# A change to a kernel

A Trainium2 kernel in Tile for eight cores. Each change is traced through the code before it is run; then its result is given, and at the end why.

## The inputs

From the reference program:

~~~python
kernel_name = 'mk_flamingo_gated_d1_seqx_r2_dc914b'
~~~

The reference program's inputs, by name, type and shape, before any split over the cores:

~~~text
x: bfloat16 [4, 2048, 512]
ctx_768: bfloat16 [4, 154, 384]
g_xattn: bfloat16 [1]
g_ffn: bfloat16 [1]
L0_xattn_Wq: bfloat16 [512, 1024]
L0_xattn_Wk: bfloat16 [384, 1024]
L0_xattn_Wv: bfloat16 [384, 1024]
L0_xattn_Wo: bfloat16 [1024, 512]
L0_xattn_bo: bfloat16 [512]
L0_ffn_router_w: bfloat16 [512, 8]
L0_ffn_w1: bfloat16 [8, 512, 2048]
L0_ffn_w2: bfloat16 [8, 2048, 512]
~~~

## The kernel

This version passes the check below. Parts that the changes do not touch are left out, as marked.

~~~python
from contextlib import ExitStack
from concourse import mybir, bass
ALU = mybir.AluOpType
ACT = mybir.ActivationFunctionType
AX = mybir.AxisListType
ENG = mybir.EngineType
BF = mybir.dt.bfloat16
F32 = mybir.dt.float32
I32 = mybir.dt.int32
PSUM = bass.MemoryType.PSUM
NT = 8
D = 512
H = 16
KEYS = 154
REM = KEYS - 128
TE = 4
RW = 516
GROUPS = [list(range(8))]
REACH = 60.0
def input_shard_spec():
    eight = ("core_a", "core_b", "hbm")
    return {
        "x": (("core_a", "core_b"), "hbm", None),
        "ctx_768": (("core_a", "core_b"), None, None),
        "L0_ffn_w1": (eight, None, None),
        "L0_ffn_w2": (eight, None, None),
    }
def kernel(tc, ins, outs):
    with tc.manual_schedule():
        _body(tc, ins, outs)
def _body(tc, ins, outs):
    nc = tc.nc
    x = ins["x"][:].rearrange("b s d -> (b s) d")
    ctx = ins["ctx_768"][:].rearrange("b s d -> (b s) d")
    wq, wk, wv, wo = (ins["L0_xattn_W" + c][:] for c in "qkvo")
    bo = ins["L0_xattn_bo"][:]
    rw = ins["L0_ffn_router_w"][:]
    w1 = ins["L0_ffn_w1"][:].rearrange("e d f -> (e d) f")
    w2 = ins["L0_ffn_w2"][:].rearrange("e f d -> (e f) d")
    out = outs[0][:].rearrange("b s d -> (b s) d")
    ag = nc.dram_tensor("ag_rows", [NT * 8 * 128, RW], BF)
    agt = ag[:].rearrange("(t r p) d -> p r t d", t=NT, r=8)
    es = ExitStack()
    const = es.enter_context(tc.tile_pool(name="const", bufs=1))
    work = es.enter_context(tc.tile_pool(name="work", bufs=2))
    early_cm = tc.tile_pool(name="early", bufs=1)
    early = early_cm.__enter__()
    pick_e = const.tile([128, 8, TE], BF, name="pick_e")
    pick_l = const.tile([128, 8, NT - TE], BF, name="pick_l")
    xt = early.tile([128, NT, D], BF, name="xt")
    ctx_s = early.tile([128, 2, 384], BF, name="ctx_s")
    wk_s = early.tile([128, 3, 1024], BF, name="wk_s")
    wq_s = early.tile([128, 4, 1024], BF, name="wq_s")
    wv_s = early.tile([128, 3, 1024], BF, name="wv_s")
    gx = early.tile([128, 2], BF, name="gx")
    bo_s = early.tile([128, D], BF, name="bo_s")
    rw_s = early.tile([128, 4, 8], BF, name="rw_s")
    wo_s = const.tile([128, 8, D], BF, name="wo_s")
    w1_s = const.tile([128, 4, 2048], BF, name="w1_s")
    w2_s = const.tile([128, 16, D], BF, name="w2_s")
    xv = x.rearrange("(t p) d -> p t d", p=128)
    wqv = wq.rearrange("(k p) n -> p k n", p=128)
    nc.scalar.preload_act_table_set("natural_log_exp_and_others")
    diff = early.tile([128, 128], BF, name="diff")
    nc.gpsimd.iota(diff[:], pattern=[[1, 128]], base=0, channel_multiplier=-1,
                   allow_small_or_imprecise_dtypes=True)
    nc.sync.dma_start(out=ctx_s[:, 0], in_=ctx[0:128])
    nc.scalar.dma_start(out=xt[:, 0:2], in_=xv[:, 0:2])
    nc.sync.dma_start(out=ctx_s[0:REM, 1], in_=ctx[128:KEYS])
    nc.sync.dma_start(out=wk_s[:], in_=wk.rearrange("(k p) n -> p k n", p=128))
    nc.sync.dma_start(out=xt[:, 2:4], in_=xv[:, 2:4])
    nc.sync.dma_start(out=wq_s[:, :, 0:512], in_=wqv[:, :, 0:512])
    nc.sync.dma_start(out=wq_s[:, :, 512:1024], in_=wqv[:, :, 512:1024])
    nc.sync.dma_start(out=xt[:, 4:8], in_=xv[:, 4:8])
    nc.sync.dma_start(out=wv_s[:], in_=wv.rearrange("(k p) n -> p k n", p=128))
    nc.sync.dma_start(out=wo_s[:], in_=wo.rearrange("(k p) n -> p k n", p=128))
    nc.sync.dma_start(out=w1_s[:], in_=w1.rearrange("(k p) f -> p k f", p=128))
    nc.sync.dma_start(out=w2_s[:], in_=w2.rearrange("(k p) d -> p k d", p=128))
    eps = const.tile([128, 1], F32, name="eps")
    nc.gpsimd.memset(eps[:], 1e-5)
    ident = const.tile([128, 128], BF, name="ident")
    nc.vector.tensor_scalar(ident[:], diff[:], 0.0, None, ALU.is_equal)
    kr = const.tile([128, 8, 64], BF, name="kr")
    nc.gpsimd.memset(kr[:], 0.0)
    nc.gpsimd.dma_start(out=gx[:, 0:1], in_=ins["g_xattn"][:].rearrange("(o f) -> o f", o=1).to_broadcast([128, 1]))
    nc.gpsimd.dma_start(out=gx[:, 1:2], in_=ins["g_ffn"][:].rearrange("(o f) -> o f", o=1).to_broadcast([128, 1]))
    nc.gpsimd.dma_start(out=bo_s[:], in_=bo.rearrange("(o d) -> o d", o=1).to_broadcast([128, D]))
    nc.gpsimd.dma_start(out=rw_s[:], in_=rw.rearrange("(k p) e -> p k e", p=128))
    ones = const.tile([128, 128], BF, name="ones")
    nc.gpsimd.memset(ones[:], 1.0)
    vr = const.tile([128, 4, 4, 65], BF, name="vr")
    nc.gpsimd.memset(vr[:], 0.0)
    for j in range(4):
        nc.gpsimd.memset(vr[32 * j:32 * j + REM, :, j, 64:65], 1.0)
    vm = const.tile([128, H, 65], BF, name="vm")
    nc.gpsimd.memset(vm[:, :, 64:65], 1.0)
    halves = early.tile([128, 2], BF, name="halves")
    nc.gpsimd.memset(halves[:], 0.0)
    nc.gpsimd.memset(halves[0:64, 0:1], 1.0)
    nc.gpsimd.memset(halves[64:128, 1:2], 1.0)
    big = early.tile([128, 2], BF, name="big")
    nc.gpsimd.memset(big[:], 0.0)
    nmt = const.tile([128, NT * 128], BF, name="nmt")
    nc.gpsimd.memset(nmt[:], 0.0)
    bo_t = early.tile([128, D], F32, name="bo_t")
    ht = early.tile([128, 4, NT * 128], BF, name="ht")
    xb = const.tile([128, NT, D], F32, name="xb")
    qt = const.tile([128, 8, NT * 128], BF, name="qt")
    kt = const.tile([128, 8, KEYS], BF, name="kt")
    ctxt = early.tile([128, 3, KEYS], BF, name="ctxt")
    x1 = [const.tile([128, D], BF, name=f"x1_{t}") for t in range(NT)]
    auxb = const.tile([128, NT, 4], BF, name="auxb")
    pick = const.tile([128, NT], BF, name="pick")
    mk_e = const.tile([128, 8, NT], BF, name="mk_e")
    nc.gpsimd.memset(mk_e[:], 0.0)
    es1 = ExitStack()
    cc = es1.enter_context(tc.collective(replica_groups=GROUPS, shared_outs=[ag[:], pick_e[:], pick_l[:]], sems=4))
    s_pick, s_row = (cc.sems[0], cc.sems[1]), (cc.sems[2], cc.sems[3])
    def rstd_of(mv, rstd, tag):
        n = mv.shape[1]
        ln = work.tile([128, n, 1], F32, name="ln", tag="ln" + tag)
        nc.scalar.activation(ln[:], mv[:, :, 1:2], ACT.Ln, bias=eps[:])
        nc.scalar.activation(rstd, ln[:], ACT.Exp, scale=-0.5)
    def moments(src, mv, tag):
        st = work.tile([128, 6], F32, name="st", tag="st" + tag, bufs=4)
        nc.vector.bn_stats(st[:], src)
        nc.vector.bn_aggr(mv, st[:])
    psa = ExitStack()
    ps1 = psa.enter_context(tc.tile_pool(name="ps_one", bufs=2, space=PSUM))
    pss = psa.enter_context(tc.tile_pool(name="ps_s", bufs=2, space=PSUM))
    pst = psa.enter_context(tc.tile_pool(name="ps_st", bufs=2, space=PSUM))
    mv1 = early.tile([128, NT, 2], F32, name="mv1")
    rs1 = early.tile([128, NT, 1], F32, name="rs1")
    hbs = {}
    def norm_stats(t0):
        for t in range(t0, t0 + 2):
            moments(xt[:, t], mv1[:, t], "a")
        rstd_of(mv1[:, t0:t0 + 2], rs1[:, t0:t0 + 2], "a")
    def norm_apply(t):
        hb = early.tile([128, D], BF, name="hb", bufs=4)
        nc.vector.tensor_scalar(hb[:], xt[:, t], mv1[:, t, 0:1], rs1[:, t], ALU.subtract, ALU.mult)
        hbs[t] = hb
    def norm_turn(t):
        tp = ps1.tile([128, 4, 128], BF, name="tp", tag="one")
        for k in range(4):
            nc.tensor.transpose(tp[:, k], hbs[t][:, k * 128:(k + 1) * 128], ident[:])
        nc.vector.tensor_copy(ht[:, :, t * 128:(t + 1) * 128], tp[:])
    def queries(ch, m, copy):
        qp = ps1.tile([128, D], F32, name="qp", tag="one")
        for k in range(4):
            nc.tensor.matmul(qp[:], lhsT=wq_s[:, k, m * 128:(m + 1) * 128],
                             rhs=ht[:, k, ch * 512:(ch + 1) * 512], start=(k == 0), stop=(k == 3))
        copy(qt[:, m, ch * 512:(ch + 1) * 512], qp[:])
    def keys(m0, n):
        kp = pst.tile([128, n, KEYS], F32, name="kp", tag="st")
        for m in range(m0, m0 + n):
            for k in range(3):
                nc.tensor.matmul(kp[:, m - m0], lhsT=wk_s[:, k, m * 128:(m + 1) * 128], rhs=ctxt[:, k],
                                 start=(k == 0), stop=(k == 2))
        nc.scalar.copy(kt[:, m0:m0 + n], kp[:])
        nc.gpsimd.tensor_copy(kr[0:64, m0:m0 + n, 0:REM], kt[0:64, m0:m0 + n, 128:KEYS])
        nc.gpsimd.tensor_copy(kr[64:128, m0:m0 + n, 32:32 + REM], kt[64:128, m0:m0 + n, 128:KEYS])
    def vals(c):
        vp = pst.tile([128, 2, D], F32, name="vp", tag="st")
        for k in range(3):
            nc.tensor.matmul(vp[:, 0], lhsT=ctxt[:, k, 0:128], rhs=wv_s[:, k, c * 512:(c + 1) * 512],
                             start=(k == 0), stop=(k == 2))
        for k in range(3):
            for j in range(4):
                nc.tensor.matmul(vp[32 * j:32 * j + REM, 1], lhsT=ctxt[:, k, 128:KEYS],
                                 rhs=wv_s[:, k, c * 512:(c + 1) * 512], start=(k == 0), stop=(k == 2),
                                 tile_position=(0, 32 * j))
        nc.scalar.copy(vm[:, 8 * c:8 * c + 8, 0:64], vp[:, 0].rearrange("p (h d) -> p h d", d=64))
        for j in range(4):
            nc.scalar.copy(
                vr[32 * j:32 * j + REM, 2 * c:2 * c + 2, j, 0:64],
                vp[32 * j:32 * j + REM, 1].rearrange("p (g j d) -> p g j d", g=2, j=4)[:, :, j])
    gram = pss.tile([128, 8, 64], F32, name="gram", tag="sp")
    gs = early.tile([128, 8, 64], BF, name="gs")
    ku = early.tile([128, 8, KEYS], BF, name="ku")
    def gram_of(m):
        for k in range(4):
            for b in range(2):
                w = wq_s[:, k, (2 * m + b) * 64:(2 * m + b + 1) * 64]
                nc.tensor.matmul(gram[64 * b:64 * b + 64, m], lhsT=w, rhs=w, start=(k == 0), stop=(k == 3))
    def gram_keys(m0, n):
        up = pst.tile([128, n, KEYS], F32, name="up", tag="st")
        for m in range(m0, m0 + n):
            for b in range(2):
                r = slice(64 * b, 64 * b + 64)
                nc.tensor.matmul(up[r, m - m0], lhsT=gs[r, m], rhs=kt[r, m], start=True, stop=True)
        nc.vector.tensor_tensor(ku[:, m0:m0 + n], up[:], kt[:, m0:m0 + n], ALU.mult)
    def lengths():
        sq = pst.tile([128, 2, 8, 2], F32, name="sq", tag="st")
        for m in range(8):
            nc.tensor.matmul(sq[:, 0, m], lhsT=ku[:, m, 0:128], rhs=halves[:], start=True, stop=True)
            nc.tensor.matmul(sq[0:REM, 1, m], lhsT=ku[:, m, 128:KEYS], rhs=halves[:], start=True, stop=True)
        nc.vector.tensor_reduce(big[:, 0:1], sq[:, 0].rearrange("p m b -> p (m b)"), AX.X, ALU.max)
        nc.vector.tensor_reduce(big[0:REM, 1:2], sq[0:REM, 1].rearrange("p m b -> p (m b)"), AX.X, ALU.max)
    wide = const.tile([1, 1], I32, name="wide")
    def compare():
        bt = pst.tile([1, 2, 128], BF, name="bt", tag="st")
        for i in range(2):
            nc.tensor.transpose(bt[:, i], big[:, i:i + 1], ident[:])
        top = early.tile([1, 1], F32, name="top")
        nc.vector.tensor_reduce(top[:], bt[:].rearrange("o i p -> o (i p)"), AX.X, ALU.max)
        nc.vector.tensor_single_scalar(wide[:], top[:], (REACH * 8.0) ** 2 / D, op=ALU.is_ge)
    norm_stats(0)
    for k in range(3):
        cp = ps1.tile([128, KEYS], BF, name="cp", tag="one")
        nc.tensor.transpose(cp[:, 0:128], ctx_s[:, 0, k * 128:(k + 1) * 128], ident[:])
        nc.tensor.transpose(cp[:, 128:KEYS], ctx_s[0:REM, 1, k * 128:(k + 1) * 128], ident[0:REM, 0:REM])
        nc.vector.tensor_copy(ctxt[:, k], cp[:])
    norm_apply(0)
    norm_apply(1)
    keys(0, 3)
    norm_turn(0)
    norm_turn(1)
    norm_stats(2)
    keys(3, 3)
    norm_apply(2)
    norm_apply(3)
    keys(6, 2)
    norm_turn(2)
    norm_turn(3)
    queries(0, 0, nc.scalar.copy)
    queries(0, 1, nc.scalar.copy)
    norm_stats(4)
    for m in range(4):
        gram_of(m)
    queries(0, 2, nc.scalar.copy)
    queries(0, 3, nc.scalar.copy)
    norm_apply(4)
    norm_apply(5)
    for m in range(4, 8):
        gram_of(m)
    nc.scalar.copy(gs[:], gram[:])
    queries(0, 4, nc.scalar.copy)
    norm_stats(6)
    queries(0, 5, nc.scalar.copy)
    gram_keys(0, 3)
    norm_turn(4)
    norm_apply(6)
    norm_apply(7)
    gram_keys(3, 3)
    queries(0, 6, nc.scalar.copy)
    gram_keys(6, 2)
    norm_turn(5)
    queries(0, 7, nc.scalar.copy)
    lengths()
    norm_turn(6)
    norm_turn(7)
    vals(0)
    compare()
    flag = nc.values_load(wide[:], engines=[ENG.PE, ENG.DVE], min_val=0, max_val=1)
    vals(1)
    slot_f = const.tile([128, 768], F32, name="slot_f")
    slot_b = const.tile([64, 256], BF, name="slot_b")
    slotp = const.tile([128, NT], F32, name="slotp")
    erev = const.tile([128, 4, 8], F32, name="erev")
# ... lines 261 to 268 left out
    ci = const.tile([128, 4], I32, name="ci")
    nc.gpsimd.iota(ci[:, 0:1], pattern=[[0, 1]], base=0, channel_multiplier=1)
    sel_m = const.tile([128, 8, 128], BF, name="sel_m")
    nc.gpsimd.tensor_scalar(
        sel_m[0:64], ident[0:64, 0:16:2].unsqueeze(2).to_broadcast([64, 8, 128]), -1.0, None, ALU.mult)
    nc.gpsimd.tensor_scalar(
        sel_m[64:128], ident[64:128, 65:80:2].unsqueeze(2).to_broadcast([64, 8, 128]), -1.0, None, ALU.mult)
    sel_r = const.tile([128, 8, 2, 32], BF, name="sel_r")
    nc.gpsimd.memset(sel_r[:], 0.0)
    nc.gpsimd.tensor_scalar(
        sel_r[0:64, :, :, 0:REM],
        ident[0:64, 0:16].rearrange("p (a b) -> p a b", b=2).unsqueeze(3).to_broadcast([64, 8, 2, REM]),
        -1.0, None, ALU.mult)
    nm = const.tile([128, 128], BF, name="nm")
    def row_max(t):
        tsl = slice(t * 128, (t + 1) * 128)
        nc.vector.memset(nm[:], 0.0)
        for h0, n in ((0, 6), (6, 6), (12, 4)):
            sp = pst.tile([128, 2, 512], F32, name="sp", tag="st")
            for i in range(n):
                h = h0 + i
                b, j = i % 2, i // 2
                r = 64 * (h % 2)
                nc.tensor.matmul(sp[:, b, j * KEYS:(j + 1) * KEYS], lhsT=qt[r:r + 64, h // 2, tsl],
                                 rhs=kt[r:r + 64, h // 2], start=True, stop=True)
            nc.vector.tensor_reduce(
                nm[:, h0:h0 + n].rearrange("p (j b) -> p b j", b=2),
                sp[:, :, 0:(n // 2) * KEYS].rearrange("p b (j s) -> p b j s", s=KEYS),
                AX.X, ALU.max)
        nc.vector.tensor_copy(nm[:, 64:80], nm[:, 0:16])
        np_ = ps1.tile([128, 128], BF, name="np_", tag="one")
        nc.tensor.transpose(np_[:], nm[:], ident[:])
        nc.vector.tensor_copy(nmt[:, tsl], np_[:])
    def guard(ch):
        with tc.If(flag > 0):
            for t in range(4 * ch, 4 * ch + 4):
                row_max(t)
    pt = [[None] * 8, [None] * 8]
    pr = [[None] * 2, [None] * 2]
    pools = {}
    def probs(ch, j):
        csl = slice(ch * 512, (ch + 1) * 512)
        sp = pst.tile([128, 2, 512], F32, name="stp", tag="st")
        for b in range(2):
            r = 64 * b
            nc.tensor.matmul(sp[:, b], lhsT=kt[r:r + 64, j, 0:128], rhs=qt[r:r + 64, j, csl],
                             start=True, stop=False)
        for b in range(2):
# ... lines 317 to 319 left out
        p = pools["att"].tile([128, 2, 512], BF, name="pt", bufs=16)
        nc.scalar.activation(p[:], sp[:], ACT.Exp, scale=0.125)
        pt[ch][j] = p
    def probs_rem(ch, gg):
        csl = slice(ch * 512, (ch + 1) * 512)
        sp = pst.tile([128, 2, 512], F32, name="srp", tag="st")
        for i in range(2):
            for b in range(2):
                pair = 2 * (2 * gg + i) + b
                nc.tensor.matmul(sp[64 * b:64 * b + 64, i], lhsT=kr[:, pair], rhs=qt[:, pair, csl],
                                 start=True, stop=False)
            for b in range(2):
# ... lines 332 to 334 left out
        p = pools["att"].tile([128, 2, 512], BF, name="pr", bufs=4)
        nc.scalar.activation(p[:], sp[:], ACT.Exp, scale=0.125)
        pr[ch][gg] = p
    o_sb, ots, x1ts, sts = {}, {}, {}, {}
    def values(t, pool, tag, g0, n):
        ch = t // 4
        lsl = slice((t % 4) * 128, (t % 4 + 1) * 128)
        if g0 == 0:
            o_sb[t] = pools["att"].tile([128, H, 64], BF, name="o_s", bufs=2)
        av = pool.tile([128, n, 512], F32, name="av", tag=tag)
        for i in range(n):
            g = g0 + i
            nc.tensor.matmul(av[:, i, 0:260], lhsT=pr[ch][g // 2][:, g % 2, lsl],
                             rhs=vr[:, g].rearrange("p j d -> p (j d)"), start=True, stop=False,
                             skip_group_check=True)
# ... lines 350 to 354 left out
        rec = work.tile([128, n, 4, 1], F32, name="rec")
# ... lines 356 to 359 left out
    def turn(t, op_):
        for m in range(8):
            nc.tensor.transpose(op_[:, m], o_sb[t][:, 2 * m:2 * m + 2].rearrange("p h d -> p (h d)"), ident[:])
        ot = pools["att"].tile([128, 8, 128], BF, name="ot", bufs=2)
        nc.scalar.copy(ot[:], op_[:])
        ots[t] = ot
    def project(t, hook=lambda m: None):
        wp = ps1.tile([128, D], F32, name="wp", tag="one")
        for m in range(8):
            nc.tensor.matmul(wp[:], lhsT=ots[t][:, m], rhs=wo_s[:, m], start=(m == 0), stop=(m == 7))
            hook(m)
        nc.vector.scalar_tensor_tensor(x1[t][:], wp[:], tg[:, 0:1], xb[:, t], ALU.mult, ALU.add)
    row_inc = [0, 0]
    def send_row(t):
        row_inc[t >= TE] += cc.remote_dma_broadcast_einops(
            agt[:, :, t, 0:D], x1[t][:], remote_sem=s_row[t >= TE], repeat="R p f -> S p R f")
    def spread(t):
        moments(x1[t][:], mv2[:, t], "b")
    def scale(t):
        rstd_of(mv2[:, t:t + 1], aux[:, t:t + 1, 2:3], "b")
    mv2 = const.tile([128, NT, 2], F32, name="mv2")
    aux = const.tile([128, NT, 4], F32, name="aux")
    lg = const.tile([128, NT, 8], F32, name="lg")
    nc.gpsimd.memset(auxb[:], 0.0)
    def turn_x1(t, xp):
        for k in range(4):
            nc.tensor.transpose(xp[:, k], x1[t][:, k * 128:(k + 1) * 128], ident[:])
        x1t = pools["att"].tile([128, 4, 128], BF, name="x1t", bufs=2)
        nc.scalar.copy(x1t[:], xp[:])
        x1ts[t] = x1t
    def route(t):
        lp = ps1.tile([128, 8], F32, name="lp", tag="one")
        for q in range(8):
            nc.tensor.matmul(lp[:], lhsT=x1ts[t][:, q % 4], rhs=rwh[:, q // 4, q % 4],
                             start=(q == 0), stop=(q == 7))
        nc.vector.tensor_scalar(lg[:, t], lp[:], aux[:, t, 2:3], None, ALU.mult)
    def choose(t0, n, pick_in, sem):
        ts = slice(t0, t0 + n)
        lm = work.tile([128, n, 1], F32, name="lm")
        nc.vector.tensor_reduce(lm[:], lg[:, ts], AX.X, ALU.max)
        ld = work.tile([128, n, 8], F32, name="ld")
        nc.vector.tensor_tensor(ld[:], lg[:, ts], lm[:].to_broadcast([128, n, 8]), ALU.subtract)
        eq = work.tile([128, n, 8], F32, name="eq")
        nc.vector.scalar_tensor_tensor(eq[:], ld[:], 0.0, erev[:, 0:n], ALU.is_ge, ALU.mult)
        nc.vector.tensor_reduce(pick[:, ts].unsqueeze(2), eq[:], AX.X, ALU.max)
        ex = work.tile([128, n, 8], F32, name="ex")
        nc.scalar.activation(ex[:], ld[:], ACT.Exp)
        inc = cc.remote_dma_broadcast_einops(
            pick_in[:], pick[:, ts], remote_sem=sem, repeat="R p f -> S p R f")
        sm = work.tile([128, n, 1], F32, name="sm")
        nc.vector.tensor_reduce(sm[:], ex[:], AX.X, ALU.add)
        nc.vector.reciprocal(sm[:], sm[:])
        nc.vector.tensor_copy(auxb[:, ts, 1:2], mv2[:, ts, 0:1])
        nc.vector.tensor_copy(auxb[:, ts, 2:3], aux[:, ts, 2:3])
        nc.vector.tensor_scalar(auxb[:, ts, 0:1], sm[:], tg[:, 1:2], None, ALU.mult)
        return inc
    def send_aux(t0, n):
        row_inc[t0 >= TE] += cc.remote_dma_broadcast_einops(
            agt[:, :, t0:t0 + n, D:RW], auxb[:, t0:t0 + n], remote_sem=s_row[t0 >= TE],
            repeat="R p t f -> S p R t f")
    guard(0)
    tg = const.tile([128, 2], F32, name="tg")
    att_cm = tc.tile_pool(name="att", bufs=2, side="right")
    pools["att"] = att_cm.__enter__()
    def small_consts():
# ... lines 425 to 434 left out
        rm = pss.tile([128, 8], F32, name="rm", tag="sp")
        for k in range(4):
            nc.tensor.matmul(rm[:], lhsT=ones[:], rhs=rw_s[:, k], start=(k == 0), stop=(k == 3))
        rmean = work.tile([128, 8], F32, name="rmean", bufs=1)
        nc.vector.tensor_scalar(rmean[:], rm[:], 1.0 / D, None, ALU.mult)
        rwc = work.tile([128, 4, 8], F32, name="rwc", bufs=1)
# ... lines 441 to 453 left out
        cf = const.tile([128, 4], F32, name="cf")
# ... lines 455 to 458 left out
    rwh = const.tile([128, 2, 4, 8], BF, name="rwh")
    uinc = const.tile([128, 128], BF, name="uinc")
    uexc = const.tile([128, 128], BF, name="uexc")
    sup = const.tile([128, 128], BF, name="sup")
    step = const.tile([128, 128], BF, name="step")
    wcol = const.tile([128, 2], BF, name="wcol")
# ... lines 465 to 473 left out
    mine = const.tile([128, 1], F32, name="mine")
    nc.vector.tensor_copy(mine[:], erev[:, 0, bass.ds(pid, 1)])
    is_mine = const.tile([128, 8], F32, name="is_mine")
    nc.vector.tensor_scalar(is_mine[:], erev[:, 0], mine[:], None, ALU.is_equal)
    is_prior = const.tile([128, 8], F32, name="is_prior")
# ... lines 479 to 482 left out
    def one(name, shape, dtype):
        return ps1.tile(shape, dtype, name=name, tag="one")
    def side(name, shape, dtype):
        return pss.tile(shape, dtype, name=name, tag="sp")
    dw = pss.tile([128, 2], F32, name="dw", tag="sp")
# ... lines 488 to 490 left out
    late = es.enter_context(tc.tile_pool(name="late", bufs=2, reuse_waits="tile"))
    def find(mk, cols, tag, n, order, compare_slots, places, got):
        tot = side("tot", [cols, 1], F32)
        nc.tensor.matmul(tot[:], lhsT=mk, rhs=ones[:, 0:1], start=True, stop=True)
        tots = late.tile([cols, 1], BF, name="tots" + tag, bufs=1)
        nc.vector.tensor_copy(tots[:], tot[:])
        dmk = late.tile([128, cols], BF, name="dmk" + tag, bufs=1)
# ... lines 498 to 506 left out
        col = late.tile([cols, 1], F32, name="col" + tag, bufs=1)
        nc.vector.tensor_copy(col[:], cps[:, 0:1])
        wsb = late.tile([cols, 131], BF, name="wsb" + tag, bufs=1)
        nc.vector.tensor_copy(wsb[:, 128:129], cps[:, 1:2])
        nc.vector.tensor_copy(wsb[:, 129:131], wcol[0:cols])
        past = late.tile([cols, n * 128], BF, name="past" + tag, bufs=1)
        compare_slots(past, col)
        nc.vector.tensor_copy(wsb[:, 0:128], wps[:])
        cnt = late.tile([128, n], F32, name="cnt" + tag, bufs=1)
        idx = late.tile([128, 2, n], F32, name="idx" + tag, bufs=1)
        got["idx"] = idx
        for a in order:
# ... lines 519 to 523 left out
            sl = late.tile([128, 2, 1], F32, name="sl", bufs=2)
            nc.vector.tensor_tensor(sl[:], places[:, a:a + 2].unsqueeze(2), gps[:, :, 128:129], ALU.subtract)
            for u in range(2):
                junk = late.tile([128, 128], BF, name="junk")
# ... lines 528 to 533 left out
            got[a] = True
    def fetch(rows, idx, n):
        nc.gpsimd.indirect_dma_start(
            out=rows, out_offset=None, in_=ag[0:n], in_offset=bass.IndirectOffsetOnAxis(ap=idx, axis=0))
    def place(rows, idx):
        ins_ = nc.gpsimd.indirect_dma_start(
            out=out, out_offset=bass.IndirectOffsetOnAxis(ap=idx, axis=0), in_=rows, in_offset=None)
        tc.declare_no_dep(ins_.ins, group="scatter", reason="tokens are distinct")
        tc.add_to_no_dep_group("scatter", ins_.ins)
    xg = [late.tile([128, RW], BF, name=f"xg{a}", bufs=1) for a in range(NT)]
    res = [late.tile([128, RW], BF, name=f"res{a}", bufs=1) for a in range(2)]
    early_find = {}
    early_rows = late.tile([128, 2], I32, name="early_rows", bufs=1)
    def find_early():
        nc.vector.tensor_scalar(mk_e[:, :, 0:TE], pick_e[:], mine[:], None, ALU.is_equal)
        yield
        def compare_slots(past, col):
            nc.vector.tensor_scalar(past[:], slot_b[:], col[:], None, ALU.is_ge)
        yield from find(mk_e[:].rearrange("p r t -> p (r t)"), 64, "a", 2, (0,), compare_slots, slotp, early_find)
        nc.vector.tensor_single_scalar(early_rows[:], early_find["idx"][:, 0], TE * 1024.0 - 1.0, op=ALU.min)
    for t in range(4):
# ... lines 555 to 562 left out
        if t >= 1:
            project(t - 1)
            send_row(t - 1)
        turn(t, one("op_", [128, 8, 128], BF))
        if t >= 2:
            turn_x1(t - 2, one("xp", [128, 4, 128], BF))
            spread(t - 2)
            scale(t - 2)
    probs_rem(1, 0)
    project(3)
# ... lines 573 to 577 left out
    def find_some(m):
        if m in (2, 5):
            next(finding)
    for t in range(4, NT):
        values(t, pst, "st", 0, 2)
        turn_x1(t - 2, side("xp", [128, 4, 128], BF))
        scale(t - 2)
        if t == 6:
            cc.wait_inc(s_pick[0], p_inc, acquire=[pick_e[:]])
            next(finding)
        values(t, pst, "st", 2, 2)
        route(t - 2)
        if t == 5:
            p_inc = choose(0, TE, pick_e, s_pick[0])
            send_aux(0, TE)
        if t > 4:
            project(t - 1, find_some if t == 6 else lambda m: None)
        if t == 5:
            send_row(4)
        turn(t, side("op_", [128, 8, 128], BF))
        spread(t - 1)
        if t == 6:
            for _ in finding:
                pass
            cc.wait_inc(s_row[0], row_inc[0], acquire=[ag[0:TE * 1024]])
            for a in range(2):
                fetch(xg[a][:], early_rows[:, a:a + 1], TE * 1024)
    send_row(5)
    turn_x1(6, side("xp", [128, 4, 128], BF))
    scale(6)
    prepared = {}
    def prepare(a, src, tag=""):
        aux = late.tile([128, 4], F32, name="auxg" + tag, bufs=3)
        nc.vector.tensor_copy(aux[:], src[:, D:RW])
        hb = late.tile([128, D], BF, name="hb2" + tag)
        nc.vector.tensor_scalar(hb[:], src[:, 0:D], aux[:, 1:2], aux[:, 2:3], ALU.subtract, ALU.mult)
        prepared[a] = (aux, hb)
    def turn_h(a, copy=nc.vector.tensor_copy, tag=""):
        aux, hb = prepared[a]
        tp = side("tp2", [128, 4, 128], BF)
        for k in range(4):
            nc.tensor.transpose(tp[:, k], hb[:, k * 128:(k + 1) * 128], ident[:])
        h2 = late.tile([128, 4, 128], BF, name="h2" + tag)
        copy(h2[:], tp[:])
        prepared[a] = (aux, h2)
    yps = {}
    def up(a, hook, gl=None):
        _, h2 = prepared[a]
        if gl is None:
            gl = late.tile([128, 16, 128], BF, name="gl")
        for f8 in range(2):
            hp = pst.tile([128, 8, 128], F32, name="hp", tag="st")
            for f in range(8):
                for k in range(4):
                    nc.tensor.matmul(hp[:, f], lhsT=w1_s[:, k, (8 * f8 + f) * 128:(8 * f8 + f + 1) * 128],
                                     rhs=h2[:, k], start=(k == 0), stop=(k == 3))
                hook(8 * f8 + f)
            nc.scalar.activation(gl[:, 8 * f8:8 * f8 + 8], hp[:], ACT.Gelu_apprx_tanh)
        return gl
    def down(gl, yp, hook):
        for f in range(16):
            nc.tensor.matmul(yp[:], lhsT=gl[:, f], rhs=w2_s[:, f], start=(f == 0), stop=(f == 15))
            hook(16 + f)
    def idle(i):
        pass
    late_cc = {}
    def last_tokens(i):
        if i == 2:
            turn_x1(7, side("xp", [128, 4, 128], BF))
            scale(7)
        if i == 5:
            route(7)
            late_cc["pick"] = choose(TE, NT - TE, pick_l, s_pick[1])
            nc.scalar.preload_act_table_set("gelu_apprx_tanh_and_others")
            send_row(6)
            send_row(7)
            send_aux(TE, NT - TE)
        if i == 6:
            next(filling)
        if i == 9:
            next(filling)
        if i == 11:
            prepare(1, xg[1])
            turn_h(1)
    c0 = late.tile([128, 1], F32, name="c0", bufs=1)
    chosen = late.tile([128, 64], BF, name="chosen", bufs=1)
    kept = late.tile([128, NT], F32, name="kept", bufs=1)
    wrong = late.tile([1, 1], I32, name="wrong", bufs=1)
    mk = late.tile([128, 128], BF, name="mk", bufs=1)
    i_inc = []
    def fill():
        tots_e = early_find["tots"]
        mke = mk_e[:].rearrange("p r t -> p (r t)")
        cp0 = side("cp0", [128, 1], F32)
        nc.tensor.matmul(cp0[:], lhsT=ones[0:64], rhs=tots_e[:], start=True, stop=True)
        nc.vector.tensor_single_scalar(c0[:], cp0[:], 256.0, op=ALU.min)
        bef_e = late.tile([64, 64], BF, name="bef_e", bufs=1)
        nc.vector.tensor_tensor(bef_e[:], uexc[0:64, 0:64], tots_e[:].to_broadcast([64, 64]), ALU.mult)
        ohx4 = late.tile([128, 8, NT, 8], BF, name="ohx", bufs=1)
        ev = erev[:, 0].unsqueeze(1).unsqueeze(1)
        nc.vector.tensor_tensor(ohx4[:, :, 0:TE], pick_e[:].unsqueeze(3).to_broadcast([128, 8, TE, 8]),
                                ev.to_broadcast([128, 8, TE, 8]), ALU.is_equal)
        yield
        rank_e = side("rank_e", [128, 64], F32)
        nc.tensor.matmul(rank_e[:], lhsT=uinc[:], rhs=mke, start=True, stop=False)
        nc.tensor.matmul(rank_e[:], lhsT=ones[0:64], rhs=bef_e[:], start=False, stop=True)
        nc.vector.scalar_tensor_tensor(chosen[:], rank_e[:], 256.5, mke, ALU.is_le, ALU.mult)
        yield
        nc.vector.tensor_tensor(ohx4[:, :, TE:NT], pick_l[:].unsqueeze(3).to_broadcast([128, 8, NT - TE, 8]),
                                ev.to_broadcast([128, 8, NT - TE, 8]), ALU.is_equal)
        ohx = ohx4[:].rearrange("p r t e -> p (r t) e")
        yield
        tot = side("tot", [64, 8], F32)
        for e in range(8):
            nc.tensor.matmul(tot[:, e:e + 1], lhsT=ohx[:, :, e], rhs=ones[:, 0:1], start=True, stop=True)
        tots = late.tile([64, 8], BF, name="tots", bufs=1)
        nc.vector.tensor_copy(tots[:], tot[:])
        before = late.tile([64, 64, 8], BF, name="before", bufs=1)
        nc.vector.tensor_tensor(before[:], uexc[0:64, 0:64].unsqueeze(2).to_broadcast([64, 64, 8]),
                                tots[:].unsqueeze(1).to_broadcast([64, 64, 8]), ALU.mult)
        yield
        num = side("num", [128, 8], F32)
        nc.tensor.matmul(num[:], lhsT=ones[0:64], rhs=tots[:], start=True, stop=True)
        pos = side("pos", [128, 512], F32)
        nc.tensor.matmul(pos[:], lhsT=uinc[:], rhs=ohx.rearrange("p c e -> p (c e)"), start=True, stop=False)
        nc.tensor.matmul(pos[:], lhsT=ones[0:64], rhs=before[:].rearrange("p c e -> p (c e)"),
                         start=False, stop=True)
        free = late.tile([128, 8], F32, name="free", bufs=1)
        nc.vector.tensor_scalar(free[:], num[:], -1.0, 1024.0, ALU.mult, ALU.add)
        own4 = late.tile([128, 8, NT], BF, name="own", bufs=1)
        nc.vector.tensor_scalar(own4[:, :, TE:NT], pick_l[:], mine[:], None, ALU.is_equal)
        nc.vector.tensor_copy(own4[:, :, 0:TE], mk_e[:, :, 0:TE])
        own = own4[:].rearrange("p r t -> p (r t)")
        over = late.tile([128, 64, 8], BF, name="over", bufs=1)
        nc.vector.scalar_tensor_tensor(over[:], pos[:].rearrange("p (c e) -> p c e", e=8), 1024.5, ohx,
                                       ALU.is_ge, ALU.mult)
        junk9 = late.tile([128, 8], F32, name="junk9")
        first = late.tile([128, 1], F32, name="first", bufs=1)
        nc.vector.scalar_tensor_tensor(junk9[:], free[:], 0.0, is_prior[:], ALU.max, ALU.mult, accum_out=first[:])
        last = late.tile([128, 1], F32, name="last", bufs=1)
        junk7 = late.tile([128, 8], F32, name="junk7")
        nc.vector.scalar_tensor_tensor(junk7[:], free[:], 0.0, is_mine[:], ALU.max, ALU.mult, accum_out=last[:])
        dm = late.tile([128, 64], BF, name="dm", bufs=1)
        nc.vector.tensor_reduce(dm[:], over[:], AX.X, ALU.max)
        n_mine = late.tile([128, 1], F32, name="n_mine", bufs=1)
        nc.vector.tensor_scalar(n_mine[:], last[:], -1.0, 1024.0, ALU.mult, ALU.add)
        nc.vector.tensor_tensor(last[:], last[:], first[:], ALU.add)
        junk6 = late.tile([128, 64], BF, name="junk6")
        kc = late.tile([128, 1], BF, name="kc", bufs=1)
        nc.vector.scalar_tensor_tensor(junk6[:], dm[:], 0.5, chosen[:], ALU.is_lt, ALU.mult, accum_out=kc[:])
        yield
        dt = side("dt", [128, 2], F32)
        nc.tensor.matmul(dt[0:64, 0:1], lhsT=dm[:], rhs=ones[:, 0:1], start=True, stop=True)
        nc.tensor.matmul(dt[:, 1:2], lhsT=ones[:], rhs=kc[:], start=True, stop=True)
        dts = late.tile([64, 1], F32, name="dts", bufs=1)
        nc.vector.scalar_tensor_tensor(own, dm[:], 0.5, own, ALU.is_lt, ALU.mult)
        nc.vector.tensor_copy(dts[:], dt[0:64, 0:1])
        bad = late.tile([128, 1], F32, name="bad", bufs=1)
        nc.vector.tensor_scalar(bad[:], dt[:, 1:2], n_mine[:], -768.5, ALU.subtract, ALU.is_lt)
        db = late.tile([64, 64], BF, name="db", bufs=1)
        nc.vector.tensor_scalar(db[:], uexc[0:64, 0:64], dts[:], None, ALU.mult)
        nok = late.tile([128, 1], F32, name="nok", bufs=1)
        nc.vector.tensor_single_scalar(nok[:], bad[:], 1.0, op=ALU.subtract)
        yield
        rank = side("rank", [128, 64], F32)
        nc.tensor.matmul(rank[:], lhsT=uinc[:], rhs=dm[:], start=True, stop=False)
        nc.tensor.matmul(rank[:], lhsT=ones[0:64], rhs=db[:], start=False, stop=True)
        nc.vector.scalar_tensor_tensor(mk[:, 0:64], chosen[:], nok[:], own, ALU.mult, ALU.add)
        c0n = late.tile([128, 1], F32, name="c0n", bufs=1)
        nc.vector.tensor_tensor(c0n[:], c0[:], nok[:], ALU.mult)
        after = late.tile([128, 64], BF, name="after", bufs=1)
        nc.vector.scalar_tensor_tensor(after[:], rank[:], first[:], dm[:], ALU.is_gt, ALU.mult)
        nc.vector.tensor_copy(wrong[:], bad[0:1])
        nc.vector.scalar_tensor_tensor(mk[:, 64:128], rank[:], last[:], after[:], ALU.is_le, ALU.mult)
        places = late.tile([128, NT], F32, name="places", bufs=1)
        sel = late.tile([128, 1, 2], F32, name="sel", bufs=1)
        def compare_slots(past, col):
            nc.vector.tensor_scalar(past[:, 256:1024], slot_f[:], col[:], None, ALU.is_ge)
            col2 = late.tile([128, 1], F32, name="col2", bufs=1)
            nc.vector.tensor_scalar(col2[:], col[:], c0n[:], 768.0, ALU.subtract, ALU.subtract)
            nc.vector.tensor_copy(places[:, 2:NT], slotp[:, 0:6])
            nc.vector.tensor_scalar(past[:, 0:256], slot_f[:, 0:256], col2[:], None, ALU.is_ge)
# ... lines 760 to 762 left out
        rows = late.tile([128, NT], I32, name="rows", bufs=1)
        next(finder)
        yield
        next(finder)
        nc.vector.tensor_scalar(places[:, 0:2], slotp[:, 0:2], c0n[:], 768.0, ALU.add, ALU.add)
        nc.vector.tensor_scalar(sel[:, 0], slotp[:, 0:2], c0n[:], 0.0, ALU.add, ALU.is_lt)
        yield
        next(finder)
        idx = full["idx"]
        nc.vector.tensor_copy(rows[:, 2:4], idx[:, 0, 2:4])
        fetch(xg[2][:], rows[:, 2:3], 8192)
        yield
        next(finder)
        de = late.tile([128, 2, 2], F32, name="de", bufs=1)
        nc.vector.tensor_tensor(de[:], early_find["idx"][:], idx[:, :, 0:2], ALU.subtract)
        nc.vector.tensor_tensor(de[:], de[:], sel[:].to_broadcast([128, 2, 2]), ALU.mult)
        nc.vector.tensor_tensor(idx[:, :, 0:2], idx[:, :, 0:2], de[:], ALU.add)
        nc.vector.tensor_copy(rows[:, 0:2], idx[:, 0, 0:2])
        fetch(res[0][:], rows[:, 0:1], 8192)
        fetch(res[1][:], rows[:, 1:2], 8192)
        fetch(xg[3][:], rows[:, 3:4], 8192)
        yield
        next(finder)
        nc.vector.tensor_scalar(kept[:, 0:2], slotp[:, 0:2], 768.0, n_mine[:], ALU.add, ALU.is_lt)
        nc.vector.tensor_tensor(kept[:, 0:2], kept[:, 0:2], sel[:, 0], ALU.max)
        yield
        next(finder, None)
        tidx = late.tile([128, NT], I32, name="tidx", bufs=1)
        nc.vector.tensor_copy(tidx[:], idx[:, 1])
        i_inc.append(cc.remote_dma_broadcast_einops(
            ridx[:], tidx[:], remote_sem=s_idx, repeat="R p f -> S p R f"))
        nc.vector.tensor_copy(rows[:, 4:NT], idx[:, 0, 4:NT])
        nc.vector.tensor_tensor(n_mine[:], n_mine[:], c0n[:], ALU.add)
        nc.vector.tensor_scalar(kept[:, 2:NT], slotp[:, 0:6], n_mine[:], None, ALU.is_lt)
        for a in range(4, NT):
            fetch(xg[a][:], rows[:, a:a + 1], 8192)
    filling = fill()
    prepare(0, xg[0])
    project(7)
    route(6)
    turn_h(0, nc.scalar.copy)
    spread(7)
    gl = up(0, last_tokens)
    cc.wait_inc(s_pick[1], late_cc["pick"], acquire=[pick_l[:]])
    cc.wait_inc(s_row[1], row_inc[1], acquire=[ag[TE * 1024:]])
    es1.close()
    att_cm.__exit__(None, None, None)
    far = es.enter_context(tc.tile_pool(name="far", bufs=1, side="right", reuse_waits="tile"))
    ridx = far.tile([128, 8, NT], I32, name="ridx")
    yall = [far.tile([128, 8, D], BF, name=f"yall{a}") for a in range(NT)]
    cc = es.enter_context(tc.collective(
        replica_groups=GROUPS, shared_outs=[ridx[:]] + [t[:] for t in yall], sems=9))
    s_idx, s_y = cc.sems[0], cc.sems[1:9]
    y_inc = {}
    def send(a):
        aux, _ = prepared[a]
        if a < 2:
            aux = late.tile([128, 1], F32, name="auxr")
            nc.vector.tensor_copy(aux[:], res[a][:, D:D + 1])
        nc.vector.tensor_tensor(aux[:, 0:1], aux[:, 0:1], kept[:, a:a + 1], ALU.mult)
        yo = late.tile([128, D], BF, name="yo", bufs=3)
        nc.vector.scalar_tensor_tensor(yo[:], yps[a][:], aux[:, 0:1], (res[a] if a < 2 else xg[a])[:, 0:D],
                                       ALU.mult, ALU.add)
        y_inc[a] = cc.remote_dma_broadcast_einops(
            yall[a][:], yo[:], remote_sem=s_y[a], repeat="R p f -> S p R f")
    def scatter(a, r0, r1):
        if r0 == 0:
            cc.wait_inc(s_y[a], y_inc[a], acquire=[yall[a][:]])
        for r in range(r0, r1):
            place(yall[a][:, r], ridx[:, r, a:a + 1])
    def filler(i):
        if (i < 16 and i % 3 == 2) or (i >= 16 and i % 3 == 1):
            next(filling, None)
    yps[0] = one("yp", [128, D], F32)
    down(gl, yps[0], filler)
    gl = up(1, filler)
    for _ in filling:
        pass
    redo = nc.values_load(wrong[:], engines=[ENG.PE, ENG.Activation, ENG.DVE], min_val=0, max_val=1)
    with tc.If(redo > 0):
        for a in range(2):
            prepare(a, res[a], "r")
            turn_h(a, tag="r")
            up(a, idle, gl)
            if a == 0:
                down(gl, yps[0], idle)
    yps[1] = one("yp", [128, D], F32)
    down(gl, yps[1], idle)
    prepare(2, xg[2])
    turn_h(2)
    send(0)
    send(1)
    cc.wait_inc(s_idx, i_inc[0], acquire=[ridx[:]])
    scatter(0, 0, 8)
    for a in range(2, NT):
        def ahead(i):
            if i == 10 and a + 1 < NT:
                prepare(a + 1, xg[a + 1])
                turn_h(a + 1)
        gl = up(a, ahead)
        yps[a] = one("yp", [128, D], F32)
        down(gl, yps[a], idle)
        if a > 2:
            scatter(a - 2, 4, 8)
        send(a)
        scatter(a - 1, 0, 4)
    scatter(NT - 2, 4, 8)
# ... lines 870 to 873 left out
~~~

## The check

Each version is built for the chip and then run in the instruction-level simulator with its race detector on. The run must end, and the outputs must be finite and agree with the reference within bounds. A version can fail by a data race, a semaphore race, a deadlock, NaN or inf, wrong values, a read of memory that it has not written, or a refusal by the build. The simulator fills memory that was never written with NaN and refuses most reads of bytes that still belong to an earlier tile. Tile gives a tile its slot at its first write; tiles of one tag take their slots in the order in which the code first writes them, while other ready work may be reordered; a deadlock over slots is found when the kernel is built.

## Change 1, to the kernel above

~~~diff
--- before.py
+++ after.py
@@ -64,13 +64,13 @@
     diff = early.tile([128, 128], BF, name="diff")
     nc.gpsimd.iota(diff[:], pattern=[[1, 128]], base=0, channel_multiplier=-1,
                    allow_small_or_imprecise_dtypes=True)
-    nc.sync.dma_start(out=ctx_s[:, 0], in_=ctx[0:128])
-    nc.scalar.dma_start(out=xt[:, 0:2], in_=xv[:, 0:2])
-    nc.sync.dma_start(out=ctx_s[0:REM, 1], in_=ctx[128:KEYS])
-    nc.sync.dma_start(out=wk_s[:], in_=wk.rearrange("(k p) n -> p k n", p=128))
+    nc.scalar.dma_start(out=ctx_s[:, 0], in_=ctx[0:128])
+    nc.scalar.dma_start(out=ctx_s[0:REM, 1], in_=ctx[128:KEYS])
+    nc.sync.dma_start(out=xt[:, 0:2], in_=xv[:, 0:2])
     nc.sync.dma_start(out=xt[:, 2:4], in_=xv[:, 2:4])
     nc.sync.dma_start(out=wq_s[:, :, 0:512], in_=wqv[:, :, 0:512])
     nc.sync.dma_start(out=wq_s[:, :, 512:1024], in_=wqv[:, :, 512:1024])
+    nc.sync.dma_start(out=wk_s[:], in_=wk.rearrange("(k p) n -> p k n", p=128))
     nc.sync.dma_start(out=xt[:, 4:8], in_=xv[:, 4:8])
     nc.sync.dma_start(out=wv_s[:], in_=wv.rearrange("(k p) n -> p k n", p=128))
     nc.sync.dma_start(out=wo_s[:], in_=wo.rearrange("(k p) n -> p k n", p=128))
@@ -82,10 +82,6 @@
     nc.vector.tensor_scalar(ident[:], diff[:], 0.0, None, ALU.is_equal)
     kr = const.tile([128, 8, 64], BF, name="kr")
     nc.gpsimd.memset(kr[:], 0.0)
-    nc.gpsimd.dma_start(out=gx[:, 0:1], in_=ins["g_xattn"][:].rearrange("(o f) -> o f", o=1).to_broadcast([128, 1]))
-    nc.gpsimd.dma_start(out=gx[:, 1:2], in_=ins["g_ffn"][:].rearrange("(o f) -> o f", o=1).to_broadcast([128, 1]))
-    nc.gpsimd.dma_start(out=bo_s[:], in_=bo.rearrange("(o d) -> o d", o=1).to_broadcast([128, D]))
-    nc.gpsimd.dma_start(out=rw_s[:], in_=rw.rearrange("(k p) e -> p k e", p=128))
     ones = const.tile([128, 128], BF, name="ones")
     nc.gpsimd.memset(ones[:], 1.0)
     vr = const.tile([128, 4, 4, 65], BF, name="vr")
@@ -102,6 +98,10 @@
     nc.gpsimd.memset(big[:], 0.0)
     nmt = const.tile([128, NT * 128], BF, name="nmt")
     nc.gpsimd.memset(nmt[:], 0.0)
+    nc.gpsimd.dma_start(out=gx[:, 0:1], in_=ins["g_xattn"][:].rearrange("(o f) -> o f", o=1).to_broadcast([128, 1]))
+    nc.gpsimd.dma_start(out=gx[:, 1:2], in_=ins["g_ffn"][:].rearrange("(o f) -> o f", o=1).to_broadcast([128, 1]))
+    nc.gpsimd.dma_start(out=bo_s[:], in_=bo.rearrange("(o d) -> o d", o=1).to_broadcast([128, D]))
+    nc.gpsimd.dma_start(out=rw_s[:], in_=rw.rearrange("(k p) e -> p k e", p=128))
     bo_t = early.tile([128, D], F32, name="bo_t")
     ht = early.tile([128, 4, NT * 128], BF, name="ht")
     xb = const.tile([128, NT, D], F32, name="xb")
@@ -132,25 +132,26 @@
     mv1 = early.tile([128, NT, 2], F32, name="mv1")
     rs1 = early.tile([128, NT, 1], F32, name="rs1")
     hbs = {}
-    def norm_stats(t0):
-        for t in range(t0, t0 + 2):
+    def norm_stats(t0, n=2):
+        for t in range(t0, t0 + n):
             moments(xt[:, t], mv1[:, t], "a")
-        rstd_of(mv1[:, t0:t0 + 2], rs1[:, t0:t0 + 2], "a")
+        rstd_of(mv1[:, t0:t0 + n], rs1[:, t0:t0 + n], "a")
     def norm_apply(t):
         hb = early.tile([128, D], BF, name="hb", bufs=4)
         nc.vector.tensor_scalar(hb[:], xt[:, t], mv1[:, t, 0:1], rs1[:, t], ALU.subtract, ALU.mult)
         hbs[t] = hb
-    def norm_turn(t):
+    def norm_turn(t, copy=nc.vector.tensor_copy):
         tp = ps1.tile([128, 4, 128], BF, name="tp", tag="one")
         for k in range(4):
             nc.tensor.transpose(tp[:, k], hbs[t][:, k * 128:(k + 1) * 128], ident[:])
-        nc.vector.tensor_copy(ht[:, :, t * 128:(t + 1) * 128], tp[:])
-    def queries(ch, m, copy):
-        qp = ps1.tile([128, D], F32, name="qp", tag="one")
+        copy(ht[:, :, t * 128:(t + 1) * 128], tp[:])
+    def queries(ch, m, copy, c0=0, n=512):
+        qp = ps1.tile([128, n], F32, name="qp", tag="one")
+        cols = slice(ch * 512 + c0, ch * 512 + c0 + n)
         for k in range(4):
             nc.tensor.matmul(qp[:], lhsT=wq_s[:, k, m * 128:(m + 1) * 128],
-                             rhs=ht[:, k, ch * 512:(ch + 1) * 512], start=(k == 0), stop=(k == 3))
-        copy(qt[:, m, ch * 512:(ch + 1) * 512], qp[:])
+                             rhs=ht[:, k, cols], start=(k == 0), stop=(k == 3))
+        copy(qt[:, m, cols], qp[:])
     def keys(m0, n):
         kp = pst.tile([128, n, KEYS], F32, name="kp", tag="st")
         for m in range(m0, m0 + n):
@@ -205,48 +206,53 @@
         top = early.tile([1, 1], F32, name="top")
         nc.vector.tensor_reduce(top[:], bt[:].rearrange("o i p -> o (i p)"), AX.X, ALU.max)
         nc.vector.tensor_single_scalar(wide[:], top[:], (REACH * 8.0) ** 2 / D, op=ALU.is_ge)
-    norm_stats(0)
+    warm = pst.tile([128, 2, 512], F32, name="warm", tag="st")
+    for i in range(36):
+        nc.tensor.matmul(warm[:, i % 2, 0:128], lhsT=ident[:], rhs=ident[:], start=True, stop=True)
+    norm_stats(0, 1)
+    norm_stats(1, 1)
+    norm_apply(0)
+    norm_stats(2, 1)
+    norm_apply(1)
     for k in range(3):
         cp = ps1.tile([128, KEYS], BF, name="cp", tag="one")
         nc.tensor.transpose(cp[:, 0:128], ctx_s[:, 0, k * 128:(k + 1) * 128], ident[:])
         nc.tensor.transpose(cp[:, 128:KEYS], ctx_s[0:REM, 1, k * 128:(k + 1) * 128], ident[0:REM, 0:REM])
-        nc.vector.tensor_copy(ctxt[:, k], cp[:])
-    norm_apply(0)
-    norm_apply(1)
-    keys(0, 3)
-    norm_turn(0)
-    norm_turn(1)
-    norm_stats(2)
-    keys(3, 3)
+        nc.scalar.copy(ctxt[:, k], cp[:])
+    norm_turn(0, nc.scalar.copy)
+    norm_stats(3, 1)
     norm_apply(2)
+    norm_turn(1, nc.scalar.copy)
     norm_apply(3)
-    keys(6, 2)
-    norm_turn(2)
-    norm_turn(3)
-    queries(0, 0, nc.scalar.copy)
-    queries(0, 1, nc.scalar.copy)
-    norm_stats(4)
+    for m in range(4):
+        queries(0, m, nc.vector.tensor_copy if m % 2 else nc.scalar.copy, 0, 256)
+    norm_turn(2, nc.scalar.copy)
+    norm_turn(3, nc.scalar.copy)
+    for m in range(4):
+        queries(0, m, nc.vector.tensor_copy if m % 2 else nc.scalar.copy, 256, 256)
     for m in range(4):
         gram_of(m)
-    queries(0, 2, nc.scalar.copy)
-    queries(0, 3, nc.scalar.copy)
-    norm_apply(4)
-    norm_apply(5)
+    queries(0, 4, nc.scalar.copy)
+    queries(0, 5, nc.vector.tensor_copy)
+    keys(0, 3)
     for m in range(4, 8):
         gram_of(m)
     nc.scalar.copy(gs[:], gram[:])
-    queries(0, 4, nc.scalar.copy)
+    keys(3, 3)
+    norm_stats(4)
+    keys(6, 2)
+    queries(0, 6, nc.scalar.copy)
+    norm_apply(4)
+    norm_apply(5)
+    gram_keys(0, 3)
+    queries(0, 7, nc.scalar.copy)
     norm_stats(6)
-    queries(0, 5, nc.scalar.copy)
-    gram_keys(0, 3)
+    gram_keys(3, 3)
     norm_turn(4)
     norm_apply(6)
     norm_apply(7)
-    gram_keys(3, 3)
-    queries(0, 6, nc.scalar.copy)
     gram_keys(6, 2)
     norm_turn(5)
-    queries(0, 7, nc.scalar.copy)
     lengths()
     norm_turn(6)
     norm_turn(7)
@@ -643,22 +649,14 @@
     late_cc = {}
     def last_tokens(i):
         if i == 2:
-            turn_x1(7, side("xp", [128, 4, 128], BF))
-            scale(7)
-        if i == 5:
             route(7)
             late_cc["pick"] = choose(TE, NT - TE, pick_l, s_pick[1])
             nc.scalar.preload_act_table_set("gelu_apprx_tanh_and_others")
             send_row(6)
             send_row(7)
             send_aux(TE, NT - TE)
-        if i == 6:
+        if i in (4, 7, 11, 14):
             next(filling)
-        if i == 9:
-            next(filling)
-        if i == 11:
-            prepare(1, xg[1])
-            turn_h(1)
     c0 = late.tile([128, 1], F32, name="c0", bufs=1)
     chosen = late.tile([128, 64], BF, name="chosen", bufs=1)
     kept = late.tile([128, NT], F32, name="kept", bufs=1)
@@ -794,14 +792,16 @@
         nc.vector.tensor_copy(rows[:, 4:NT], idx[:, 0, 4:NT])
         nc.vector.tensor_tensor(n_mine[:], n_mine[:], c0n[:], ALU.add)
         nc.vector.tensor_scalar(kept[:, 2:NT], slotp[:, 0:6], n_mine[:], None, ALU.is_lt)
-        for a in range(4, NT):
-            fetch(xg[a][:], rows[:, a:a + 1], 8192)
+        got_rows.append(rows)
+    got_rows = []
     filling = fill()
     prepare(0, xg[0])
     project(7)
     route(6)
     turn_h(0, nc.scalar.copy)
+    turn_x1(7, side("xp", [128, 4, 128], BF))
     spread(7)
+    scale(7)
     gl = up(0, last_tokens)
     cc.wait_inc(s_pick[1], late_cc["pick"], acquire=[pick_l[:]])
     cc.wait_inc(s_row[1], row_inc[1], acquire=[ag[TE * 1024:]])
@@ -831,6 +831,9 @@
         for r in range(r0, r1):
             place(yall[a][:, r], ridx[:, r, a:a + 1])
     def filler(i):
+        if i == 24 and 1 not in prepared:
+            prepare(1, xg[1])
+            turn_h(1)
         if (i < 16 and i % 3 == 2) or (i >= 16 and i % 3 == 1):
             next(filling, None)
     yps[0] = one("yp", [128, D], F32)
@@ -848,10 +851,13 @@
                 down(gl, yps[0], idle)
     yps[1] = one("yp", [128, D], F32)
     down(gl, yps[1], idle)
+    send(0)
     prepare(2, xg[2])
     turn_h(2)
-    send(0)
     send(1)
+    rows = got_rows[0]
+    for a in range(4, NT):
+        fetch(xg[a][:], rows[:, a:a + 1], 8192)
     cc.wait_inc(s_idx, i_inc[0], acquire=[ridx[:]])
     scatter(0, 0, 8)
     for a in range(2, NT):
~~~

### Trace

1. The hunks, in order.
   - Input DMAs: `ctx_s` moves to the scalar queue, `xt[:, 0:2]` to sync, and `wk_s` behind both `wq_s` halves.
   - The gpsimd loads of `gx`, `bo_s` and `rw_s` move behind the memsets.
   - `norm_stats` takes `n`, `norm_turn` takes `copy`, and `queries` takes `c0, n`.
   - A `warm` tile is added on tag "st" with 36 matmuls. The opening is reordered: `ctxt` copies go to ScalarE, queries of chunk 0 for m 0 to 3 are split at column 256, and `keys` comes later.
   - `last_tokens`: `turn_x1(7)` and `scale(7)` leave, `route(7)` and the sends move to i == 2, `next(filling)` runs at i 4, 7, 11, 14, and `prepare(1)` leaves.
   - `fill`: the fetches of xg 4 to 7 leave and `got_rows` is filled.
   - `turn_x1(7)` and `scale(7)` come before `up(0)`.
   - `filler` prepares expert block 1 at i == 24.
   - `send(0)` moves ahead of `prepare(2)`, and the four fetches follow `send(1)`.

2. Input loads. Each DMA writes the same bytes as before, and every reader follows in code. `ident` reads `diff`, not a load. The first printed uses of `gx`, `bo_s` and `rw_s` are in or after `small_consts`, part of which is left out, and the loads still stand earlier. Tile supplies the semaphores, so changing queue removes no wait. These DMAs write disjoint destinations, so unordered completion between them is harmless.

3. Warm tile. `warm[:, i % 2, 0:128]` is F32 [128, 2, 512], 4 KiB or two banks; each matmul stays in one bank. PSUM holds ps1 2 × 1, pss 2 × 1 and pst 2 × 2, in all 8 banks. Does an unread tile block tag "st"? Its users are 36 finite matmuls on TensorE, and its release depends only on them. `ident` is written by VectorE before. Nothing reads warm. Closed.

4. Norm stages. `norm_stats(0, 1)` fills `mv1[:, 0:1]` and `rs1[:, 0:1]`; `norm_apply(0)` follows `norm_stats(1, 1)`. Trips 2 and 3 precede their applies likewise. "hb" has 4 slots: applies 0 to 3 take all four, and `norm_apply(4)` takes slot 0 after `norm_turn(0)`. Applies 6 and 7 need the slots of 2 and 3, whose turns stand far earlier. The `lna` tile has n of 1 or 2 under one tag, sized to the maximum. No cycle.

5. Queries. With c0 = 0, n = 256, `rhs=ht[:, k, 0:256]` needs turns 0 and 1, both issued. With c0 = 256 the columns 256:512 need turns 2 and 3, issued just before. m 4 to 7 use full 512. The column sets 0:256 and 256:512 cover `qt[:, 0:4, 0:512]`. `qp` F32 n = 512 fills one bank, n = 256 half; start on k == 0 clears only its own slot's bank. ScalarE and VectorE may both read PSUM. The two slots of tag "one" are separate banks, so alternating copy engines do not share one.

6. Keys and gram. `gram_of` reads only `wq_s`. `gs` is copied after m = 7. `gram_keys(0, 3)` needs `kt[:, 0:3]` and `gs`: `keys(0, 3)` and the copy stand before. `gram_keys(3, 3)` follows `keys(3, 3)`, `gram_keys(6, 2)` follows `keys(6, 2)`. `lengths` follows all three. The opening is sound.

7. Token tile 7. `project(7)` writes `x1[7]`, then `turn_x1(7)`, `spread(7)` writes `mv2[:, 7]`, `scale(7)` writes `aux[:, 7]`. `route(7)` at i == 2 reads `x1ts[7]` and `aux[:, 7]`. The "x1t" tag has two slots; tile 7 takes the slot of tile 5, which `route(5)` read in the loop. The att pool closes only after `up(0)`. Order holds.

8. The filling count. `up(0, last_tokens)` calls `hook(8 * f8 + f)` for i 0 to 15, so all of 4, 7, 11, 14 fire.
   - i = 4: `cp0`, `bef_e`, and `ohx4[:, :, 0:TE]` from `pick_e`. `pick_e` was acquired at t == 6.
   - i = 7: `rank_e` and `chosen`.
   - i = 11: `nc.vector.tensor_tensor(ohx4[:, :, TE:NT], pick_l[:].unsqueeze(3)...`. This reads `pick_l`.
   - i = 14: `tot`, `tots`, `before`, all derived from it.

   Before the change only two resumes stood in this hook, ending at `chosen`.

9. Who writes `pick_l`? No memset or local copy is printed for it. Its only writer is `choose(TE, NT - TE, pick_l, s_pick[1])` at i == 2, a remote broadcast from all eight cores. The ordering is `cc.wait_inc(s_pick[1], late_cc["pick"], acquire=[pick_l[:]])`, which stands after `gl = up(0, last_tokens)`. Is there an earlier wait covering it? `s_pick[0]` and `s_row[0]` were waited at t == 6, before this broadcast was issued, and they belong to other transfers. None of the local dependencies includes the arrival from the seven peers. The VectorE read at i = 11 therefore has no wait on those writes.

10. Can timing hide it? The Trainium skill (DMA: Bandwidth & Descriptors) puts about 2 µs of fixed cost on a DMA and says only the full semaphore count means the data landed. From i = 2 to i = 11 lie 36 matmuls of 128 columns, about 2 µs at the warm 56 ns gap, and the read itself hangs on VectorE work released around i = 7. So the eight writes are likely in flight or unlanded at the read, and cores may be skewed besides. Even on a lucky schedule nothing orders the pair. A read before landing would also see unwritten bytes, a neighbouring symptom of the same fault.

11. Remaining places. `s_idx` and `ridx` are bound after `up(0)`; the fourth resume stops at the yield after `before`, short of them. `filler` reaches i == 24 because `down` calls `hook(16 + f)`, so `prepared[1]` exists before `up(1, filler)`; `xg[1]` was fetched at t == 6. `got_rows = []` is bound before the first resume, and `fill` has appended by the end of the drain `for _ in filling`, before `got_rows[0]`. Fetches 4 to 7 stand before `prepare(4, ...)`. `send(0)` reads `kept`, complete after the drain, and `yps[0]`. These hold. Some lines of `fill` and `find` are left out; none of those of `fill` stands before its third yield.

12. Weighing. The one fault is the unguarded read of `pick_l` at i = 11, present on every schedule. It should be met first as a data race between VectorE's read and the incoming remote writes; a report as an unwritten read is the second possibility. The forecast is a data race.

Verdict before the run: it fails with a data race (chance of passing: 3 in 100).

### Result

The version failed with a data race.

~~~text
concourse.bass_interp.WorkerRaceCondition: Worker process crashed during simulation: 1 (exit code 1), 2 (exit code 1), 3 (exit code 1), 5 (exit code 1), 6 (exit code 1), 7 (exit code 1), 8 (exit code 1)
Worker 1 raised bass_rust.RaceCondition: Multi-core race on pick_l_106: prior op issued by core 0, current op issued by core 0 (detected on core 0)
READ(pick_l_106) without proper synchronization with prior op WRITE(pick_l_106) that updates collective_1_88 to 2, but this READ only waited on collective_1_88 >= 0.
Prior Instruction I-1861 :  PL RemoteDMABroadcastHostgenTriggerAnt wait:S[DVE_88]>=230 out=[dt.bfloat16@pick_l_106_set:[[32, 128], [1, 32]]] in=[dt.bfloat16@pick_176_set+4:[[8, 128], [1, 4]]] contiguous_bytes=8 remote_sem=102 remote_sem_name=collective_1_88 local_sem_update=SyncUpdate(sync_type='semaphore', id=133, ant_name='DMAHOSTGEN1_88', update_mode='sem-add-imm', update_value=16, update_reg=None) src_stride_d=0 src_stride_i=262144 src_stride_j=0 dst_stride_s=8 dst_stride_i=262144 dst_stride_j=0 dim_i=128 dim_j=1 dst_shared=False cce=0 cce_dtype=0 replica_group_size=8 port_peer_only=False  [cut]
Current Instruction I-1921 : DVE TensorTensor wait:S[DMAHOSTGEN1_88]>=48 out=[dt.bfloat16@ohx_1885_set+32:[[512, 128], [64, 8], [1, 32]]] in=[dt.bfloat16@pick_l_106_set:[[32, 128], [1, 32], [0, 8]], dt.float32@erev_628_set:[[32, 128], [0, 8], [0, 4], [1, 8]]] op=AluOpType.is_equal  update:S[DVE_88]++1 layer=timed_kernel
Prior Instruction Traceback:
File "kernel.py", line 30, in kernel
_body(tc, ins, outs)
File "kernel.py", line 805, in _body
gl = up(0, last_tokens)
File "kernel.py", line 640, in up
hook(8 * f8 + f)
File "kernel.py", line 653, in last_tokens
late_cc["pick"] = choose(TE, NT - TE, pick_l, s_pick[1])
File "kernel.py", line 413, in choose
inc = cc.remote_dma_broadcast_einops(
Fil
~~~

## Trying a fix

Step 9 found it: the message's READ, I-1921, is the third resume's `ohx4[:, :, TE:NT]`; the WRITE, I-1861, is `choose`'s broadcast, one sender's 2 on `collective_1_88`. The reader waited for 0. `pick_l` must be acquired before that resume, keeping the change's schedule.

~~~diff
--- before.py
+++ after.py
@@ -656,4 +656,6 @@
             send_row(7)
             send_aux(TE, NT - TE)
+        if i == 11:
+            cc.wait_inc(s_pick[1], late_cc["pick"], acquire=[pick_l[:]])
         if i in (4, 7, 11, 14):
             next(filling)
@@ -804,5 +806,4 @@
     scale(7)
     gl = up(0, last_tokens)
-    cc.wait_inc(s_pick[1], late_cc["pick"], acquire=[pick_l[:]])
     cc.wait_inc(s_row[1], row_inc[1], acquire=[ag[TE * 1024:]])
     es1.close()
~~~

Every read of `pick_l` now follows the declaration, so VectorE waits for the whole count. The peers issue their sends at i == 2 and need nothing from this later read, so no cycle arises. The count is announced once, on the first collective, and no tile moves. The remaining risk is a fault after i = 11 that the race hid, likely in the moved fetches or `prepare(1)`; that seems small. Chance of passing: 88 in 100.

The patched version passed the check.

The run confirms that the acquire at i == 11 removes the race and that nothing behind it fails the check; the patched version was not run on a chip. It cures the fault, adding only the wait that the read needs, and no part of the change is taken back. VectorE work queued behind the read, and the `tot` matmuls at i = 14, may now wait for the peers. No hunk was tested alone.

## Why change 1 failed

A wait_inc like this one holds nothing by itself: of the accesses of its acquire buffers, only the later-coded ones wait, a settled fact of the tools. Before the change the resumes inside `up(0, last_tokens)` ended at `chosen`; those that read `pick_l` came from `filler`, past the declaration.

On a chip (not run) the printed code shows harm: with a peer's push late, `ohx4` is built from bytes that are not its choices, so this is more than a checker's objection.

The trace in hindsight. The forecast was right, and by the real cause: steps 8 and 9 decided it. The counts in steps 8 and 10 hold: i = 3 to 11 gives nine f values of four matmuls, 36, about 2.0 µs at 56 ns each.

One loose wording, in step 1: its "expert block 1" is token block 1 of this core's fetched rows, as `prepare(1, xg[1])` shows.

Step 10's "likely in flight" is a timing estimate that no run confirms. The patched version keeps the reordered opening, the split queries, the warm tile and the late fetches, so the doubts of steps 2 to 7 and 11 are settled for the check. Step 2 partly rests on the left-out lines of `small_consts`.

To carry over. When a change moves an access of a remotely written buffer earlier, check that the access is still ordered after the remote write, here by a `cc.wait_inc` that acquires the buffer and stands before the access in code. Where a generator holds the access, count which yield each resume reaches.
